# Second layer's self and neighbour products moved from fp32 to split fp16 operands, with a shared scale for the fused weights and no separate x1 staging

A Trainium2 kernel in raw Bass, reviewed for correctness before it was run.

## The reference

~~~python
import numpy as np
import jax
import jax.numpy as jnp
def _softmax(x, axis=-1):
    return jax.nn.softmax(x, axis=axis)
def _gelu(x):
    return jax.nn.gelu(x, approximate=True)
def _silu(x):
    return jax.nn.silu(x)
def _sigmoid(x):
    return jax.nn.sigmoid(x)
def _layernorm(x, axis=-1, eps=1e-05):
    m = jnp.mean(x, axis=axis, keepdims=True)
    v = jnp.var(x, axis=axis, keepdims=True)
    return (x - m) / jnp.sqrt(v + eps)
def _scatter_add(tgt, idx, src, axis=0):
    return tgt.at[idx].add(src)
def _segment_sum(src, seg, n):
    return jax.ops.segment_sum(src, seg, n)
kernel_name = 'mk_adj_resnorm_d2_adj_r2_df4b3c'
def setup_inputs(seed: int=0):
    np.random.seed(seed)
    _w = jnp.asarray
    def _rec_inputs():
        import jax
        import jax.numpy as jnp
        _gk = jax.random.key(seed)
        x = -0.0002928 + 1 * jax.random.normal(jax.random.fold_in(_gk, 1), (4096, 256), jnp.float32)
        _a = jax.random.bernoulli(jax.random.fold_in(_gk, 2), 0.00195312, (4096, 4096))
        adj = _a.astype(jnp.int32)
        return (x, adj)
    x, adj = _rec_inputs()
    def _L0_gnn_setup():
        import jax, jax.numpy as jnp
        import numpy as np
        EPS = 1e-08
        key = jax.random.key(seed)
        k1, k2, k3 = jax.random.split(key, 3)
        N, IN_DIM, OUT_DIM = (4096, 256, 256)
        h = jax.random.normal(k1, (N, IN_DIM), dtype=jnp.float32)
        adj = jax.random.randint(k2, (N, N), 0, 2, dtype=jnp.int32)
        W = jax.random.normal(k3, (OUT_DIM, IN_DIM), dtype=jnp.float32) * (1.0 / np.sqrt(IN_DIM))
        return {'h': h, 'adj': adj, 'W': W}
    _L0_gnn_all = _L0_gnn_setup()
    _L0_gnn_in = {k: v for k, v in _L0_gnn_all.items() if k in ('W',)}
    del _L0_gnn_all
    def _L1_gnn_setup():
        import jax, jax.numpy as jnp
        import numpy as np
        N, D_IN, D_OUT = (4096, 256, 256)
        key = jax.random.key(seed)
        ks = jax.random.split(key, 8)
        scale_in = 1.0 / np.sqrt(D_IN)
        scale_cat = 1.0 / np.sqrt(2 * D_OUT)
        return {'x': jax.random.normal(ks[0], (N, D_IN), dtype=jnp.float32), 'adj': jax.random.randint(ks[1], (N, N), 0, 2, dtype=jnp.int32), 'W_self': jax.random.uniform(ks[2], (D_IN, D_OUT), jnp.float32, -scale_in, scale_in), 'b_self': jax.random.uniform(ks[3], (D_OUT,), jnp.float32, -scale_in, scale_in), 'W_nb': jax.random.uniform(ks[4], (D_IN, D_OUT), jnp.float32, -scale_in, scale_in), 'b_nb': jax.random.uniform(ks[5], (D_OUT,), jnp.float32, -scale_in, scale_in), 'W_comb': jax.random.uniform(ks[6], (2 * D_OUT, D_OUT), jnp.float32, -scale_cat, scale_cat), 'b_comb': jax.random.uniform(ks[7], (D_OUT,), jnp.float32, -scale_cat, scale_cat)}
    _L1_gnn_all = _L1_gnn_setup()
    _L1_gnn_in = {k: v for k, v in _L1_gnn_all.items() if k in ('W_self', 'b_self', 'W_nb', 'b_nb', 'W_comb', 'b_comb')}
    del _L1_gnn_all
    return {'x': x, 'adj': adj, 'L0_gnn_W': _L0_gnn_in['W'], 'L1_gnn_W_self': _L1_gnn_in['W_self'], 'L1_gnn_b_self': _L1_gnn_in['b_self'], 'L1_gnn_W_nb': _L1_gnn_in['W_nb'], 'L1_gnn_b_nb': _L1_gnn_in['b_nb'], 'L1_gnn_W_comb': _L1_gnn_in['W_comb'], 'L1_gnn_b_comb': _L1_gnn_in['b_comb']}
def reference(x, adj, L0_gnn_W, L1_gnn_W_self, L1_gnn_b_self, L1_gnn_W_nb, L1_gnn_b_nb, L1_gnn_W_comb, L1_gnn_b_comb):
    import jax
    import jax.numpy as jnp
    def _L0_gnn_ref(h, adj, W):
        import jax, jax.numpy as jnp
        import numpy as np
        EPS = 1e-08
        Wh = h @ W.T
        N = Wh.shape[0]
        norms = jnp.linalg.norm(Wh, axis=1, keepdims=True)
        sim = Wh @ Wh.T / (norms * norms.T + EPS)
        mask = (adj > 0) | jnp.eye(N, dtype=bool)
        sim_masked = jnp.where(mask, sim, -jnp.inf)
        alpha = jax.nn.softmax(sim_masked, axis=1)
        return alpha @ Wh
    def _L1_gnn_ref(x, adj, W_self, b_self, W_nb, b_nb, W_comb, b_comb):
        import jax, jax.numpy as jnp
        import numpy as np
        N, D_IN, D_OUT = (4096, 256, 256)
        mask = (adj > 0).astype(x.dtype)
        deg = jnp.sum(mask, axis=1, keepdims=True)
        agg = mask @ x / jnp.maximum(deg, 1.0)
        self_f = x @ W_self + b_self
        nb_f = agg @ W_nb + b_nb
        combined = jnp.concatenate([self_f, nb_f], axis=-1)
        out = combined @ W_comb + b_comb
        return jax.nn.relu(out)
    x = _layernorm(x + _L0_gnn_ref(x, adj, L0_gnn_W), axis=-1)
    x = _layernorm(x + _L1_gnn_ref(x, adj, L1_gnn_W_self, L1_gnn_b_self, L1_gnn_W_nb, L1_gnn_b_nb, L1_gnn_W_comb, L1_gnn_b_comb), axis=-1)
    return x
_drawn_inputs = setup_inputs
def setup_inputs(seed=0):
    import zlib
    import numpy as np
    out = dict(_drawn_inputs(seed))
    spreads = {}
    factors = {'L1_gnn_b_self': 6.224, 'L1_gnn_b_nb': 5.27, 'L1_gnn_b_comb': 3.169}
    for name, (base, spread) in spreads.items():
        noise = np.random.default_rng([zlib.crc32(name.encode()), seed]).standard_normal(out[name].shape)
        drawn = base * np.exp(spread * noise) if base else spread * noise
        out[name] = jnp.asarray(drawn.astype(out[name].dtype))
    for name, factor in factors.items():
        out[name] = (out[name] * factor).astype(out[name].dtype)
    return out
~~~

## The kernel before

This version passed the check below.

Parts that the change does not touch are left out, as marked.

~~~python
import concourse.bass as bass
from concourse import mybir
from contextlib import ExitStack
import math
N, D, P = 4096, 256, 128
KD = D // P
NT = N // P
SUB = 4
SW = SUB * P
NS = N // SW
BITS = 8
NC = NT // BITS
UNITS = BITS // 2
UPS = NC * UNITS
QUARTER = N // 4
VW = 2 * D + 2
LOW = D + 2
LEAD = 3
RING = 2 * SUB
PACKED = ((1, 2, 2, 2), (1, 1, 1, 2), (1, 1, 1, 1), (1, 1, 1, 1), (0, 1, 1, 1), (0, 1, 1, 1), (0, 1, 1, 0), (0, 0, 0, 0))
EPS_SIM = 1e-8
EPS_LN = 1e-5
SIM_SCALE = 1024.0
VAL_TOP = 8192.0
X1_SCALE = 2048.0
WORD_BIAS = (2 ** BITS - 1) / 2.0
MASK_ONE = 2.0
EXP_BIAS = -1.0 + 13.0 * math.log(2.0)
def gnn_kernel(nc, x, adj, w0, w_self, b_self, w_nb, b_nb, w_comb, b_comb, out):
    f32, f16, bf16 = mybir.dt.float32, mybir.dt.float16, mybir.dt.bfloat16
    u16, u8, i32 = mybir.dt.uint16, mybir.dt.uint8, mybir.dt.int32
    ALU, ACT, AX = mybir.AluOpType, mybir.ActivationFunctionType, mybir.AxisListType
    ds = bass.ds
    ctx = ExitStack()
    with ctx:
        def sb(name, shape, dt):
            return ctx.enter_context(nc.sbuf_tensor(name, shape, dt))
        def sem(name):
            return ctx.enter_context(nc.semaphore(name))
        X = sb("X", [P, NT, D], f32)
# ... lines 41 to 58 left out
        diag2 = sb("diag2", [P, P], f16)
        square_junk = sb("square_junk", [P, SUB * D], u8)
        bcol = sb("bcol", [P, 2 * KD], f32)
        norm2 = sb("norm2", [P, NT], f32)
        rnorm = sb("rnorm", [P, SUB], f32)
        mixed = sb("mixed", [P, SUB, D], f32)
        minus_half = sb("minus_half", [P, SUB], f32)
        plus_half = sb("plus_half", [P, 1], f32)
        big = sb("big", [P, 4], f32)
        exp_bias = sb("exp_bias", [P, 1], f32)
        degree = sb("degree", [P, NT, 4], f32)
        rdeg = sb("rdeg", [P, NT], f32)
        rsum = sb("rsum", [P, SUB], f32)
        stats = sb("stats", [P, SUB, 6], f32)
        mean_sum, mean_gap, gap2, squares, mean = (
            sb(n, [P, SUB], f32) for n in ("mean_sum", "mean_gap", "gap2", "squares", "mean"))
        rstd = sb("rstd", [P, SUB], f32)
        stage = row_words[:, SUB:RING, :].rearrange("p t w -> p (t w)").bitcast(f32).rearrange(
            "p (t d) -> p t d", d=D)
# ... lines 78 to 91 left out
              for m in (mask_flat[:, 0:4 * SW], mirror_flat[:, 0:4 * SW])]
        unit = mask_flat[:, 4 * SW:8 * SW].bitcast(f16).rearrange("p (h t d) -> p h t d", h=2, t=SUB)
        x_stage = [stage[:, :, :], mirror_flat[:, 4 * SW:8 * SW].bitcast(f32).rearrange("p (t d) -> p t d", d=D)]
        mask16 = mask_flat.bitcast(f16).rearrange("p (b w) -> p b w", w=SW)
        mask_pairs = mask_flat.bitcast(f16).rearrange("p (q w) -> p q w", w=2 * SW)
        x1s = values
        Xc = X[:, :, :].rearrange("p (b c) d -> p c b d", c=NC)
        x1c = x1s[:, :, :].rearrange("p (b c) d -> p c b d", c=NC)
        late = similar[:, :, :, :].rearrange("p h k n -> p (h k n)").bitcast(f32)
        aggT = late[:, 0:1024].rearrange("p (k n) -> p k n", k=KD)
        x1T = late[:, 1024:2048].rearrange("p (t k n) -> p t k n", t=SUB, k=KD)
        feat = late[:, 2048:3072].rearrange("p (t d) -> p t d", d=D)
        result = late[:, 3072:4096].rearrange("p (t d) -> p t d", d=D)
        ps = ctx.enter_context(nc.psum_tensor("ps", [P, 8, 512], f32))
        ps_flat = ps[:, :, :].rearrange("p b w -> p (b w)")
        sim_ps = [ps_flat[:, 0:1024], ps_flat[:, 1024:2048]]
        word_ps = sim_ps[1].bitcast(bf16)
        wh_ps = [ps_flat[:, 1024:2048], ps_flat[:, 2048:3072]]
        out_ps = ps[:, 4:8, :]
        kept = nc.dram_tensor("kept_exps", (NS, NC, NS, NC, P, 2, P), f16, kind="Internal").ap()
# ... lines 112 to 116 left out
        w_t, w_tc = sem("w_transposed"), sem("w_copied")
        bc_done, fused, fused_copied = sem("bias_columns"), sem("weights_fused"), sem("fused_copied")
        xt_done, xt_copied = sem("x_transposed"), sem("x_copied")
        wh_done, wh_copied, sq_done = sem("wh_done"), sem("wh_copied"), sem("squares_done")
        n2_done, rn_done = sem("norm2_done"), sem("rnorm_done")
        unit_hi, unit_done = sem("unit_high"), sem("unit_done")
        ut_done, ut_copied = sem("unit_transposed"), sem("unit_copied")
        top_done, max_done, all_max, scale_done, vscale_done = (
            sem("row_max_done"), sem("max_done"), sem("all_max"), sem("scale_done"), sem("vscale_done"))
        vh_done, vl_done = sem("values_high"), sem("values_low")
        adj_ready = [sem("adj_ready0"), sem("adj_ready1")]
        signed, scaled, summed, packed = sem("signed"), sem("scaled"), sem("quarters_summed"), sem("rows_packed")
        kept_done = {b: sem(f"kept_done{b}") for b in range(1, NS)}
        mirror_ready = {b: sem(f"mirror_ready{b}") for b in range(NS - 1)}
        words_t, words_first, words_rest = sem("words_transposed"), sem("words_first"), sem("words_rest")
        unpacked, diag_done = sem("unpacked"), sem("diag_done")
        sims, exps, highs, lows, masked, attended = (
            sem("sims"), sem("exps"), sem("highs"), sem("lows"), sem("masked"), sem("attended"))
        rs_done, rs_scaled, attn_read = sem("rsum_done"), sem("rsum_scaled"), sem("attn_read")
# ... lines 136 to 145 left out
        block = ctx.enter_context(nc.Block())
        def since(eng, s, v):
            if not (isinstance(v, int) and v <= 0):
                eng.wait_ge(s, v)
# ... lines 150 to 197 left out
        VALUE_ORDER = [0] + list(range(NS - 1, 0, -1))
# ... lines 199 to 211 left out
        def _(sp):
            xv = x.rearrange("(t p) d -> p t d", p=P)
            def load_adj(tile, r):
                sp.dma_start(adj_in[:, r % 2, :],
                             adj[ds(tile * P, P), r * QUARTER:(r + 1) * QUARTER]).then_inc(adj_ready[r % 2], 16)
            def next_adj(tile, r):
                sp.wait_ge(signed, quarter(tile, r))
                load_adj(tile if r < 2 else tile + 1, (r + 2) % 4)
            def stage_x(g, odd):
                since(sp, xt_done, g - 1)
                sp.dma_start(x_stage[odd], xv[:, ds(g * SUB, SUB), :]).then_inc(staged[odd], 16)
            stage_x(0, 0)
            stage_x(1, 1)
# ... lines 225 to 233 left out
            def load_mirror(s, c, k):
                for kk in mirrored(s, k):
                    b = 2 * pair_of(k) + kk
                    user = last_mirror(s, c, k)
                    if user:
                        sp.wait_ge(masked, unit_at(*user) + 1)
                    sp.wait_ge(kept_done[s], 16 * NC * s)
                    sp.dma_start_transpose(
                        mirror_in[:, k % 2, kk, :, :],
                        kept[b, ds(c, 1), s, :, :, :, :].rearrange("o r p h n -> (o r p) (h n)")).then_inc(
                            mirror_ready[b], 16)
            def keep_exps(s, c, k):
                for kk in computed(s, k):
                    b = 2 * pair_of(k) + kk
                    if b > s:
                        sp.wait_ge(lows, computed_before(s, c, k) + 1)
                        sp.dma_start(kept[s, :, b, ds(c, 1), :, :, :].rearrange("t o p h n -> p t (o h n)"),
                                     exps_split[:, k % 2, kk, :, :, :].rearrange("p t h n -> p t (h n)")).then_inc(
                                         kept_done[b], 16)
            def traffic(s, c, c0):
                end = isinstance(c, int) and c == NC - 1
                if s == 0:
                    some = NT // NC
                    sp.dma_start(X[:, ds(c * some, some), :], xv[:, ds(c * some, some), :]).then_inc(x_in, 16)
                for k in range(UNITS):
                    for tile, q in quarters_packed(s, c, c0, k):
# ... lines 260 to 272 left out
                for c0, c1 in spans(s):
                    apart = c1 == NC or s == NS - 2
                    if c1 - apart - c0 == 1:
                        traffic(s, c0, c0)
                    elif c1 - apart > c0:
                        with sp.Fori(c0, c1 - apart) as c:
                            traffic(s, c, c0)
                    if apart:
                        traffic(s, c1 - 1, c0)
            def stage_x1(s):
                sp.dma_start(stage[:, :, :], X[:, ds(s * SUB, SUB), :]).then_inc(staged[0], 16)
            def store(s):
                sp.wait_ge(ln_done, NS + s + 1)
                sp.dma_start(out[ds(s * SW, SW), :].rearrange("(t p) d -> p t d", p=P),
                             result).then_inc(stored, 16)
            sp.wait_ge(ln_done, NS)
            stage_x1(0)
            with sp.Fori(1, NS) as s:
                sp.wait_ge(x1t_done, s)
                stage_x1(s)
                store(s - 1)
            store(NS - 1)
            sp.wait_ge(stored, 16 * NS)
        @block.gpsimd
        def _(pool):
            for t in (ident32, ident16, identb, diag2):
                nc.gpsimd.memset(t[:], 0.0)
            nc.gpsimd.memset(minus_half[:], -0.5)
            nc.gpsimd.memset(plus_half[:], 0.5)
            nc.gpsimd.memset(exp_bias[:], EXP_BIAS).then_inc(pool_step, 1)
            pool.wait_ge(pool_step, 1)
            for t, one in ((ident32, 1.0), (ident16, 1.0), (identb, 1.0), (diag2, MASK_ONE)):
                last = nc.gpsimd.affine_select(out=t[:], in_=t[:], compare_op=ALU.not_equal, fill=one, base=0,
                                               pattern=[[-1, P]], channel_multiplier=1)
            last.then_inc(consts, 1)
            with pool.Fori(0, NS) as g:
                pool.wait_ge(n2_done, g + 1)
                nc.gpsimd.tensor_tensor(out=rnorm[:], in0=rnorm[:], in1=minus_half[:], op=ALU.pow).then_inc(rn_done, 1)
            pool.wait_ge(max_done, 1)
            nc.gpsimd.partition_all_reduce(big[:, 1:2], big[:, 0:1], P, bass.bass_isa.ReduceOp.max).then_inc(all_max, 1)
            pool.wait_ge(all_max, 1)
            nc.gpsimd.tensor_tensor(out=big[:, 2:3], in0=big[:, 1:2], in1=minus_half[:, 0:1], op=ALU.pow)
            nc.gpsimd.tensor_tensor(out=big[:, 3:4], in0=big[:, 1:2], in1=plus_half[:], op=ALU.pow).then_inc(
                scale_done, 1)
            with pool.Fori(0, 2 * NS) as at:
                pool.wait_ge(var_done, at + 1)
                nc.gpsimd.tensor_tensor(out=rstd[:], in0=rstd[:], in1=minus_half[:], op=ALU.pow).then_inc(
                    rstd_done, 1)
        @block.tensor
        def _(pe):
            def transpose_weights(bank, w):
                for ko in range(KD):
                    for ki in range(KD):
                        last = nc.tensor.transpose(ps[:, bank, ki * D + ko * P:ki * D + (ko + 1) * P],
# ... lines 327 to 331 left out
            def transpose_x(g, odd):
                since(pe, xt_copied, g)
                pe.wait_ge(staged[odd], 8 * (g - odd) + 16)
                for t in range(SUB):
                    for k in range(KD):
# ... lines 337 to 444 left out
            def attention_tile(s):
# ... lines 446 to 452 left out
                if s == 0:
                    pe.wait_ge(fused_copied, 2)
                if not early:
                    transpose_words(s)
# ... lines 457 to 472 left out
            for k in range(UNITS - LEAD, UNITS):
                attend(NS - 1, NC - 1, k)
            def aggregate(s, c, bs=range(BITS), ready=None, start=None):
                first = isinstance(c, int) and c == 0 if start is None else start
                end = isinstance(c, int) and c == NC - 1
                for b in bs:
                    pe.wait_ge(mask_ready, BITS * (NC * s + c) + b + 1 if ready is None else ready)
                    for k in range(KD):
                        for h in range(2):
# ... lines 482 to 493 left out
                pe.wait_ge(x1_split, 2)
                aggregate(0, 1, most)
                pe.wait_ge(x1_split, 4)
                aggregate(0, 0, [BITS - 1])
                aggregate(0, 1, [BITS - 1])
                aggregate(0, 2)
                pe.wait_ge(x1_split, 5)
            def transpose_x1(s):
                since(pe, x1t_copied, s)
                pe.wait_ge(staged[0], 16 * (NS // 2 + s + 1))
                for t in range(SUB):
                    for k in range(KD):
                        at = 1024 + (t * KD + k) * P
                        last = nc.tensor.transpose(
                            ps_flat[:, at:at + P],
                            stage[:, t, k * P:(k + 1) * P], ident32[:])
                last.then_inc(x1t_done, 1)
            def own_features(s, tiles):
                pe.wait_ge(x1t_copied, s + 1)
                since(pe, feat_sum, SUB * s)
                for t in tiles:
                    for k in range(KD):
                        last = nc.tensor.matmul(ps[:, 4 + t, 0:D], x1T[:, t, k, :], M1[:, k, :],
                                                start=(k == 0), stop=(k == KD - 1))
                if tiles[-1] == SUB - 1:
                    last.then_inc(own_done, 1)
            def neighbour_features(s):
                pe.wait_ge(agg_copied, 2 * s + 2)
                pe.wait_ge(feat_b, s + 1)
                for t in range(SUB):
                    for k in range(KD):
                        last = nc.tensor.matmul(ps[:, 4 + t, D:2 * D], aggT[:, k, t * P:(t + 1) * P], M2[:, k, :],
                                                start=(k == 0), stop=(k == KD - 1))
                    last.then_inc(feat_done, 1)
            def finish_tile(s):
                transpose_x1(s)
                aggregate(s, NC - 1, range(BITS // 2))
                own_features(s, range(SUB // 2))
                aggregate(s, NC - 1, range(BITS // 2, BITS))
                own_features(s, range(SUB // 2, SUB))
            aggregate_first()
            finish_tile(0)
            with pe.Fori(1, NS) as s:
                pe.wait_ge(agg_copied, 2 * s)
                aggregate(s, 0)
                neighbour_features(s - 1)
                with pe.Fori(1, NC - 1) as c:
                    aggregate(s, c)
                finish_tile(s)
            neighbour_features(NS - 1)
        @block.scalar
        def _(act):
            def rows(w):
                return w.rearrange("(k p) d -> p k d", p=P)
            act.dma_start(w0_in, rows(w0)).then_inc(w0_ready, 16)
            for dst, w in ((wself_in, w_self), (wnb_in, w_nb)):
                act.dma_start(dst, rows(w)).then_inc(w_in, 16)
            act.dma_start(wcomb_in, rows(w_comb)).then_inc(wc_in, 16)
            for i, b in enumerate((b_self, b_nb)):
                for k in range(KD):
                    act.dma_start(bcol[:, KD * i + k:KD * i + k + 1],
                                  b[k * P:(k + 1) * P].rearrange("(p o) -> p o", o=1)).then_inc(wc_in, 16)
            act.dma_start(bcomb_in, b_comb.rearrange("(o d) -> o d", o=1).broadcast_to([P, D])).then_inc(wc_in, 16)
            for i, wT in enumerate((wselfT, wnbT)):
                act.wait_ge(w_t, 2 + i)
                nc.scalar.copy(wT, ps[:, 6 + i, :].rearrange("p (k d) -> p k d", k=KD)).then_inc(w_tc, 1)
            def keep_wh(g, odd):
                act.wait_ge(wh_done, g + 1)
# ... lines 562 to 568 left out
            def keep_unit(g):
                act.wait_ge(ut_done, g + 1)
                nc.scalar.copy(similar[:, :, :, ds(g * SW, SW)].rearrange("p h k n -> p (h k) n"),
                               ps_flat[:, 3072:4096].bitcast(f16).rearrange("p (a n) -> p a n", a=2 * KD)).then_inc(
                                   ut_copied, 1)
            def take_signs(tile, r):
                act.wait_ge(adj_ready[r % 2], 16 * (2 * tile + r // 2) + 16)
                since(act, summed, 3 * tile + (-1, 0, 1, 1)[r])
                nc.scalar.activation(signs[:, r % 2, :], adj_in[:, r % 2, :], ACT.Sign, bias=minus_half[:, 0:1],
                                     accum_out=degree[:, ds(tile, 1), r:r + 1].rearrange("p o h -> p (o h)")
                                     ).then_inc(signed, 1)
            act.wait_ge(consts, 1)
            for r in range(2):
# ... lines 582 to 589 left out
                    keep_unit(g - 1)
            take_signs(SUB - 1, 2)
            take_signs(SUB - 1, 3)
            keep_wh(NS - 1, 1)
            keep_unit(NS - 2)
            act.wait_ge(fused, 1)
            nc.scalar.copy(M1[:, :, :], ps[:, 2, :].rearrange("p (k d) -> p k d", k=KD))
            nc.scalar.copy(M2[:, :, :], ps[:, 3, :].rearrange("p (k d) -> p k d", k=KD)).then_inc(fused_copied, 1)
            keep_unit(NS - 1)
            def high_values(k):
                for _, g in value_groups(k):
                    nc.scalar.activation(values[:, g * SUB:(g + 1) * SUB, 0:D], Wh[:, g * SUB:(g + 1) * SUB, :],
                                         ACT.Copy, scale=big[:, 2:3]).then_inc(vh_done, 1)
            act.wait_ge(vscale_done, 1)
            high_values(0)
            def unit_exps(s, c, k):
                kks = computed(s, k)
                if not kks:
                    return
                f = computed_before(s, c, k)
                z = sim_ps[k % 2][:, kks[0] * SW:2 * SW]
                act.wait_ge(sims, f + 1)
                nc.scalar.activation(z, z, ACT.Exp, bias=exp_bias[:], scale=1.0 / SIM_SCALE ** 2).then_inc(exps, 1)
                act.wait_ge(exps, f + 1)
                since(act, masked, unit_at(s, c, k) - 1)
# ... lines 615 to 621 left out
            def iteration(s, c, c0, begin):
                for k in range(UNITS):
                    if begin and k == 0:
                        act.wait_ge(words_t, s + 1)
                        act.wait_ge(vl_done, NS if s else 1)
                        nc.scalar.activation(words[:, s, 0, :], word_ps[:, 0:SW], ACT.Copy, bias=WORD_BIAS,
                                             scale=0.5).then_inc(words_first, 1)
                    unit_exps(s, c, k)
                    if begin and s == 0 and k + 1 < UNITS:
# ... lines 631 to 633 left out
            def high_x1(c, b1):
                nc.scalar.mul(x1c[:, ds(c, 1), 0:b1, 0:D].rearrange("p o b d -> p (o b) d"),
                              Xc[:, ds(c, 1), 0:b1, :].rearrange("p o b d -> p (o b) d"), X1_SCALE).then_inc(x1_hi, 1)
            def last_iteration(c, c0):
                iteration(NS - 1, c, c0, False)
                act.wait_ge(attended, unit_at(NS - 1, c, 0))
                act.wait_ge(ln_done, NS - 1)
                high_x1(c - 1, BITS - 1)
            for s in range(NS):
                iteration(s, 0, 0, True)
                over_c(act, s, last_iteration if s == NS - 1 else lambda c, c0: iteration(s, c, c0, False))
            act.wait_ge(attended, UPS * NS)
            high_x1(NC - 1, BITS - 1)
            act.wait_ge(ln_done, NS)
            nc.scalar.mul(x1s[:, NT - SUB:NT, 0:D], X[:, NT - SUB:NT, :], X1_SCALE).then_inc(x1_hi, 1)
            def keep_layer_operands(s):
                act.wait_ge(x1t_done, s + 1)
                since(act, own_done, s)
                nc.scalar.copy(x1T, ps_flat[:, 1024:2048].rearrange("p (t k n) -> p t k n", t=SUB, k=KD)).then_inc(
                    x1t_copied, 1)
                act.wait_ge(mask_used, BITS * NC * (s + 1))
                since(act, feat_done, SUB * s)
                nc.scalar.mul(aggT[:, 0, :], ps[:, 0, :], 1.0 / (MASK_ONE * X1_SCALE)).then_inc(agg_copied, 1)
            keep_layer_operands(0)
            with act.Fori(1, NS) as s:
                keep_layer_operands(s)
        @block.vector
        def _(dve):
            dve.wait_ge(w_t, 1)
            nc.vector.tensor_copy(w0T, ps[:, 4, :].rearrange("p (k d) -> p k d", k=KD)).then_inc(w_tc, 1)
            nc.vector.memset(values[:, :, D:D + 2], 1.0)
            def copy_xt(g, odd):
                dve.wait_ge(xt_done, g + 1)
                since(dve, wh_done, g - 1)
                nc.vector.tensor_copy(xT[odd], ps_flat[:, 0:1024].rearrange("p (t k n) -> p t k n", t=SUB, k=KD)).then_inc(
                    xt_copied, 1)
            def guard_norms(g):
                dve.wait_ge(sq_done, g + 1)
                since(dve, unit_done, g)
                nc.vector.tensor_scalar(rnorm[:], norm2[:, ds(g * SUB, SUB)], EPS_SIM, 1.0 / SIM_SCALE ** 2,
                                        ALU.add, ALU.mult).then_inc(n2_done, 1)
            def split_units(g):
                dve.wait_ge(rn_done, g + 1)
# ... lines 677 to 688 left out
            def add_quarter(tile, r):
                if r == 0:
                    return
                dve.wait_ge(signed, quarter(tile, r))
                nc.vector.tensor_scalar(signs[:, r % 2, :], signs[:, r % 2, :], float(4 ** r), None,
                                        ALU.mult).then_inc(scaled, 1)
                dve.wait_ge(scaled, 4 * tile + r)
                since(dve, summed, 3 * tile + r - 1)
# ... lines 697 to 699 left out
                nc.vector.tensor_tensor(out=all_sums, in0=signs[:, 0, :] if r == 1 else all_sums,
                                        in1=signs[:, r % 2, :], op=ALU.add).then_inc(summed, 1)
            def finish_row(tile, slot):
                dve.wait_ge(summed, 3 * tile + 3)
                nc.vector.tensor_scalar(weighed[:, 1, :], weighed[:, 1, :], 2.0, None, ALU.mult).then_inc(scaled, 1)
                dve.wait_ge(scaled, 4 * tile + 4)
                nc.vector.tensor_tensor(out=row_words[:, ds(slot, 1), :].rearrange("p o w -> p (o w)"),
                                        in0=weighed[:, 0, :], in1=weighed[:, 1, :], op=ALU.add).then_inc(packed, 1)
            def quarter_words(tile, r):
                add_quarter(tile, r)
# ... lines 710 to 735 left out
            dve.wait_ge(sq_done, NS)
            nc.vector.tensor_reduce(out=big[:, 0:1], in_=norm2[:], op=ALU.max, axis=AX.X).then_inc(top_done, 1)
            dve.wait_ge(top_done, 1)
            nc.vector.tensor_scalar(big[:, 0:1], big[:, 0:1], EPS_SIM, None, ALU.add).then_inc(max_done, 1)
            split_units(NS - 1)
            quarter_words(SUB - 1, 3)
            dve.wait_ge(fused, 1)
            nc.vector.tensor_tensor(out=bias[:], in0=ps[:, 4, 0:D], in1=bcomb_in, op=ALU.add).then_inc(
                fused_copied, 1)
            dve.wait_ge(scale_done, 1)
            nc.vector.tensor_scalar(big[:, 2:3], big[:, 2:3], VAL_TOP, None, ALU.mult)
            nc.vector.tensor_scalar(big[:, 3:4], big[:, 3:4], 1.0 / VAL_TOP, None, ALU.mult).then_inc(vscale_done, 1)
            dve.wait_ge(vscale_done, 1)
            def low_values(k):
                for at, g in value_groups(k):
                    dve.wait_ge(vh_done, at + 1)
                    nc.vector.scalar_tensor_tensor(values[:, g * SUB:(g + 1) * SUB, LOW:LOW + D],
                                                   Wh[:, g * SUB:(g + 1) * SUB, :], big[:, 2:3],
                                                   values[:, g * SUB:(g + 1) * SUB, 0:D],
                                                   ALU.mult, ALU.subtract).then_inc(vl_done, 1)
            low_values(0)
            def unpack(s, c, k):
                n = unit_at(s, c, k)
                since(dve, masked, n - (UNITS - 1))
                w = words[:, s, ds(c, 1), :].rearrange("p a w -> p (a w)")
                for b in (2 * pair_of(k), 2 * pair_of(k) + 1):
                    last = nc.vector.tensor_scalar(mask[:, b, :], w, 14 - b, 0x4000,
                                                   ALU.logical_shift_left, ALU.bitwise_and)
                last.then_inc(unpacked, 1)
                if s // 2 == pair_of(k):
                    dve.wait_ge(unpacked, n + 1)
                    own = mask16[:, s, ds(c * P, P)]
                    nc.vector.tensor_tensor(out=own, in0=own, in1=diag2[:], op=ALU.max).then_inc(diag_done, 1)
            def unit_low(s, c, k):
                kks = computed(s, k)
# ... lines 771 to 775 left out
                nc.vector.tensor_tensor(out=split[:, :, 1, :], in0=z, in1=split[:, :, 0, :],
                                        op=ALU.subtract).then_inc(lows, 1)
            def unit_mask(s, c, k):
                n = unit_at(s, c, k)
# ... lines 780 to 800 left out
            def read_attention(s):
# ... lines 802 to 806 left out
                dve.wait_ge(rs_done, s + 1)
                nc.vector.tensor_scalar(rsum[:], rsum[:], big[:, 3:4], None, ALU.mult).then_inc(rs_scaled, 1)
                dve.wait_ge(rs_scaled, s + 1)
                for t in range(SUB):
                    row = X[:, ds(SUB * s + t, 1), :].rearrange("p o d -> p (o d)")
                    nc.vector.scalar_tensor_tensor(mixed[:, t, :], out_ps[:, t, 0:D], rsum[:, t:t + 1], row,
                                                   ALU.mult, ALU.add).then_inc(attn_read, 1)
            def moments_of(tiles, at):
                since(dve, ln_done, at)
                for t in range(SUB):
                    last = nc.vector.bn_stats(stats[:, t, :], tiles(t))
                last.then_inc(st_done, 1)
                dve.wait_ge(st_done, at + 1)
                even, odd = stats[:, :, 0:3], stats[:, :, 3:6]
                nc.vector.tensor_tensor(out=mean_sum[:], in0=even[:, :, 1], in1=odd[:, :, 1], op=ALU.add)
                nc.vector.tensor_tensor(out=mean_gap[:], in0=even[:, :, 1], in1=odd[:, :, 1], op=ALU.subtract)
                nc.vector.tensor_tensor(out=squares[:], in0=even[:, :, 2], in1=odd[:, :, 2],
                                        op=ALU.add).then_inc(parts_done, 1)
                dve.wait_ge(parts_done, 2 * at + 1)
                nc.vector.tensor_scalar(mean[:], mean_sum[:], 0.5, None, ALU.mult)
                nc.vector.tensor_tensor(out=gap2[:], in0=mean_gap[:], in1=mean_gap[:], op=ALU.mult)
                nc.vector.tensor_scalar(squares[:], squares[:], 1.0 / D, EPS_LN, ALU.mult, ALU.add).then_inc(
                    parts_done, 1)
                dve.wait_ge(parts_done, 2 * at + 2)
                nc.vector.scalar_tensor_tensor(rstd[:], gap2[:], 0.25, squares[:], ALU.mult, ALU.add).then_inc(
                    var_done, 1)
            def normalise(dst, tiles, at):
                dve.wait_ge(rstd_done, at + 1)
                for t in range(SUB):
                    last = nc.vector.tensor_scalar(dst(t), tiles(t), mean[:, t:t + 1], rstd[:, t:t + 1],
                                                   ALU.subtract, ALU.mult)
                last.then_inc(ln_done, 1)
            def x_tile(s):
                return lambda t: X[:, ds(SUB * s + t, 1), :].rearrange("p o d -> p (o d)")
            def mixed_tile(t):
                return mixed[:, t, :]
            def iteration(s, c, c0, finish):
                for k in range(UNITS):
# ... lines 845 to 847 left out
                    if finish and k == 0:
                        nc.vector.tensor_scalar(words[:, s, 1:NC, :].rearrange("p c w -> p (c w)"),
                                                word_ps[:, SW:NC * SW], 0.5, WORD_BIAS,
                                                ALU.mult, ALU.add).then_inc(words_rest, 1)
                    unit_low(s, c, k)
                    unit_mask(s, c, k)
# ... lines 854 to 866 left out
            def slot_base(s, c0, tile):
                t = tile if isinstance(tile, int) else tiles_packed(s, c0, c0)[0]
                return t - t % RING
            def low_x1(c, b1, at):
                dve.wait_ge(x1_hi, at)
                place = x1c[:, ds(c, 1), 0:b1, :].rearrange("p o b w -> p (o b) w")
                nc.vector.scalar_tensor_tensor(place[:, :, LOW:LOW + D],
                                               Xc[:, ds(c, 1), 0:b1, :].rearrange("p o b d -> p (o b) d"), X1_SCALE,
                                               place[:, :, 0:D], ALU.mult, ALU.subtract).then_inc(x1_split, 1)
            def last_iteration(c, c0):
                iteration(NS - 1, c, c0, False)
                low_x1(c - 1, BITS - 1, c)
            for s in range(NS):
                iteration(s, 0, 0, True)
                over_c(dve, s, last_iteration if s == NS - 1 else lambda c, c0: iteration(s, c, c0, False))
            def unpack_late(s, c, bs=range(BITS), used=None):
                w = words[:, ds(s, 1), ds(c, 1), :].rearrange("p o a w -> p (o a w)")
                for b in bs:
                    since(dve, mask_used, BITS * (NC * s + c - 1) + b + 1 if used is None else used)
                    nc.vector.tensor_scalar(mask[:, b, :], w, 14 - b, 0x4000,
                                            ALU.logical_shift_left, ALU.bitwise_and).then_inc(mask_ready, 1)
            dve.wait_ge(signed, 4 * NT)
            nc.vector.tensor_reduce(out=rdeg[:], in_=degree[:], op=ALU.add, axis=AX.X).then_inc(deg_sum, 1)
            dve.wait_ge(deg_sum, 1)
            nc.vector.tensor_scalar(rdeg[:], rdeg[:], 0.5, N / 2.0, ALU.mult, ALU.add).then_inc(deg_max, 1)
            dve.wait_ge(deg_max, 1)
            nc.vector.tensor_scalar(rdeg[:], rdeg[:], 1.0, None, ALU.max).then_inc(deg_max, 1)
            dve.wait_ge(deg_max, 2)
            nc.vector.reciprocal(rdeg[:], rdeg[:]).then_inc(rdeg_done, 1)
            dve.wait_ge(masked, UPS * NS)
            unpack_late(0, 0)
            read_attention(NS - 1)
            dve.wait_ge(attn_read, SUB * NS)
            moments_of(mixed_tile, NS - 1)
            unpack_late(0, 1, range(BITS // 2))
            normalise(x_tile(NS - 1), mixed_tile, NS - 1)
            unpack_late(0, 1, range(BITS // 2, BITS - 1))
            dve.wait_ge(ln_done, NS)
            dve.wait_ge(x1_hi, NC + 1)
            nc.vector.scalar_tensor_tensor(x1s[:, NT - SUB:NT, LOW:LOW + D], X[:, NT - SUB:NT, :], X1_SCALE,
                                           x1s[:, NT - SUB:NT, 0:D], ALU.mult, ALU.subtract).then_inc(x1_split, 1)
            low_x1(NC - 1, BITS - 1, NC)
            unpack_late(0, 1, [BITS - 1], 2 * BITS - 1)
            unpack_late(0, 2)
            unpack_late(0, 3)
            def keep_aggregate(s):
                dve.wait_ge(mask_used, BITS * NC * (s + 1))
                since(dve, feat_done, SUB * s)
                nc.vector.tensor_scalar(aggT[:, 1, :], ps[:, 1, :], 1.0 / (MASK_ONE * X1_SCALE), None,
                                        ALU.mult).then_inc(agg_copied, 1)
            def bias_features(s):
                dve.wait_ge(own_done, s + 1)
                since(dve, ln_done, NS + s)
                nc.vector.tensor_tensor(out=feat, in0=ps[:, 4:8, 0:D],
                                        in1=bias[:].rearrange("p (o d) -> p o d", o=1).broadcast_to([P, SUB, D]),
                                        op=ALU.add).then_inc(feat_b, 1)
            def sum_features(s):
                dve.wait_ge(feat_b, s + 1)
                for t in range(SUB + 1):
                    if t < SUB:
                        dve.wait_ge(feat_done, SUB * s + t + 1)
                        nc.vector.scalar_tensor_tensor(feat[:, t, :], ps[:, 4 + t, D:2 * D],
                                                       rdeg[:, ds(SUB * s + t, 1)], feat[:, t, :],
                                                       ALU.mult, ALU.add).then_inc(feat_sum, 1)
                    if t > 0:
                        dve.wait_ge(feat_sum, SUB * s + t)
                        last = nc.vector.scalar_tensor_tensor(feat[:, t - 1, :], feat[:, t - 1, :], 0.0,
                                                              X[:, ds(SUB * s + t - 1, 1), :].rearrange("p o d -> p (o d)"),
# ... lines 935 to 957 left out
_INS = ['x', 'adj', 'L0_gnn_W', 'L1_gnn_W_self', 'L1_gnn_b_self', 'L1_gnn_W_nb', 'L1_gnn_b_nb',
        'L1_gnn_W_comb', 'L1_gnn_b_comb']
def kernel(**inputs):
# ... lines 961 to 966 left out
    for name in _INS:
        a = _np.ascontiguousarray(inputs[name])
        arrays[f"in_{name}_dram"] = a
        args.append(nc.dram_tensor(f"in_{name}_dram", a.shape, _mybir.dt.from_np(a.dtype), kind="ExternalInput").ap())
    args.append(nc.dram_tensor("out_0_dram", (N, D), _mybir.dt.float32, kind="ExternalOutput").ap())
# ... lines 972 to 975 left out
~~~

## The change

The fused weights M1 and M2, the layer input and the neighbour aggregate are each split into an fp16 high part and an fp16 remainder. Each product becomes three fp16 matmuls (high·high, high·low, low·high) accumulated in fp32. M1 and M2 share one scale, derived from their largest per-partition sum of squares, and it is undone in `bias_features` and in `rdeg`. The transposes read the split already held in `x1s`, so the SP staging of X goes away, and the split weights reuse the first half of `adj_in` once all adjacency has been consumed.

~~~diff
--- before.py
+++ after.py
@@ -18,8 +18,9 @@
 LEAD = 3
 RING = 2 * SUB
 PACKED = ((1, 2, 2, 2), (1, 1, 1, 2), (1, 1, 1, 1), (1, 1, 1, 1), (0, 1, 1, 1), (0, 1, 1, 1), (0, 1, 1, 0), (0, 0, 0, 0))
 EPS_SIM = 1e-8
+EPS_M = 1e-30
 EPS_LN = 1e-5
 SIM_SCALE = 1024.0
 VAL_TOP = 8192.0
 X1_SCALE = 2048.0
@@ -64,8 +65,10 @@
         mixed = sb("mixed", [P, SUB, D], f32)
         minus_half = sb("minus_half", [P, SUB], f32)
         plus_half = sb("plus_half", [P, 1], f32)
         big = sb("big", [P, 4], f32)
+        msum = sb("msum", [P, 2], f32)
+        mscale = sb("mscale", [P, 4], f32)
         exp_bias = sb("exp_bias", [P, 1], f32)
         degree = sb("degree", [P, NT, 4], f32)
         rdeg = sb("rdeg", [P, NT], f32)
         rsum = sb("rsum", [P, SUB], f32)
@@ -97,10 +100,11 @@
         x1s = values
         Xc = X[:, :, :].rearrange("p (b c) d -> p c b d", c=NC)
         x1c = x1s[:, :, :].rearrange("p (b c) d -> p c b d", c=NC)
         late = similar[:, :, :, :].rearrange("p h k n -> p (h k n)").bitcast(f32)
-        aggT = late[:, 0:1024].rearrange("p (k n) -> p k n", k=KD)
-        x1T = late[:, 1024:2048].rearrange("p (t k n) -> p t k n", t=SUB, k=KD)
+        aggT = late[:, 0:1024].bitcast(f16).rearrange("p (h k n) -> p h k n", h=2, k=KD)
+        x1T = late[:, 1024:2048].bitcast(f16).rearrange("p (h k n) -> p h k n", h=2, k=KD)
+        Ms = adj_in[:, 0, :].bitcast(f16).rearrange("p (m h k d) -> p m h k d", m=2, h=2, k=KD)
         feat = late[:, 2048:3072].rearrange("p (t d) -> p t d", d=D)
         result = late[:, 3072:4096].rearrange("p (t d) -> p t d", d=D)
         ps = ctx.enter_context(nc.psum_tensor("ps", [P, 8, 512], f32))
         ps_flat = ps[:, :, :].rearrange("p b w -> p (b w)")
@@ -122,8 +126,12 @@
         unit_hi, unit_done = sem("unit_high"), sem("unit_done")
         ut_done, ut_copied = sem("unit_transposed"), sem("unit_copied")
         top_done, max_done, all_max, scale_done, vscale_done = (
             sem("row_max_done"), sem("max_done"), sem("all_max"), sem("scale_done"), sem("vscale_done"))
+        msq_done, m_steps, msum_done, msum_all, mpow_done, mscale_done, m_hi, m_split = (
+            sem("m_squares_done"), sem("m_steps"), sem("m_sums_done"), sem("m_sums_all"), sem("m_powers_done"), sem("mscale_done"),
+            sem("m_high"), sem("m_split"))
+        agg_hi, agg_hi1 = sem("agg_high"), sem("agg_high1")
         vh_done, vl_done = sem("values_high"), sem("values_low")
         adj_ready = [sem("adj_ready0"), sem("adj_ready1")]
         signed, scaled, summed, packed = sem("signed"), sem("scaled"), sem("quarters_summed"), sem("rows_packed")
         kept_done = {b: sem(f"kept_done{b}") for b in range(1, NS)}
@@ -278,21 +286,14 @@
                         with sp.Fori(c0, c1 - apart) as c:
                             traffic(s, c, c0)
                     if apart:
                         traffic(s, c1 - 1, c0)
-            def stage_x1(s):
-                sp.dma_start(stage[:, :, :], X[:, ds(s * SUB, SUB), :]).then_inc(staged[0], 16)
             def store(s):
                 sp.wait_ge(ln_done, NS + s + 1)
                 sp.dma_start(out[ds(s * SW, SW), :].rearrange("(t p) d -> p t d", p=P),
                              result).then_inc(stored, 16)
-            sp.wait_ge(ln_done, NS)
-            stage_x1(0)
-            with sp.Fori(1, NS) as s:
-                sp.wait_ge(x1t_done, s)
-                stage_x1(s)
-                store(s - 1)
-            store(NS - 1)
+            with sp.Fori(0, NS) as s:
+                store(s)
             sp.wait_ge(stored, 16 * NS)
         @block.gpsimd
         def _(pool):
             for t in (ident32, ident16, identb, diag2):
@@ -313,8 +314,15 @@
             pool.wait_ge(all_max, 1)
             nc.gpsimd.tensor_tensor(out=big[:, 2:3], in0=big[:, 1:2], in1=minus_half[:, 0:1], op=ALU.pow)
             nc.gpsimd.tensor_tensor(out=big[:, 3:4], in0=big[:, 1:2], in1=plus_half[:], op=ALU.pow).then_inc(
                 scale_done, 1)
+            pool.wait_ge(msum_done, 1)
+            nc.gpsimd.partition_all_reduce(mscale[:, 1:2], mscale[:, 0:1], P, bass.bass_isa.ReduceOp.max).then_inc(
+                msum_all, 1)
+            pool.wait_ge(msum_all, 1)
+            nc.gpsimd.tensor_tensor(out=mscale[:, 2:3], in0=mscale[:, 1:2], in1=plus_half[:], op=ALU.pow)
+            nc.gpsimd.tensor_tensor(out=mscale[:, 1:2], in0=mscale[:, 1:2], in1=minus_half[:, 0:1],
+                                    op=ALU.pow).then_inc(mpow_done, 1)
             with pool.Fori(0, 2 * NS) as at:
                 pool.wait_ge(var_done, at + 1)
                 nc.gpsimd.tensor_tensor(out=rstd[:], in0=rstd[:], in1=minus_half[:], op=ALU.pow).then_inc(
                     rstd_done, 1)
@@ -499,43 +507,44 @@
                 aggregate(0, 2)
                 pe.wait_ge(x1_split, 5)
             def transpose_x1(s):
                 since(pe, x1t_copied, s)
-                pe.wait_ge(staged[0], 16 * (NS // 2 + s + 1))
+                dst = ps_flat[:, 1024:2048].bitcast(f16)
+                for h in range(2):
+                    for k in range(KD):
+                        for t in range(SUB):
+                            at = (h * KD + k) * SW + t * P
+                            col = (LOW if h else 0) + k * P
+                            last = nc.tensor.transpose(
+                                dst[:, at:at + P],
+                                x1s[:, ds(SUB * s + t, 1), col:col + P].rearrange("p o n -> p (o n)"), ident16[:])
+                last.then_inc(x1t_done, 1)
+            def times_m(out, operand, t, m):
+                terms = [(ho, hm, k) for ho, hm in ((0, 0), (0, 1), (1, 0)) for k in range(KD)]
+                for i, (ho, hm, k) in enumerate(terms):
+                    last = nc.tensor.matmul(out, operand[:, ho, k, t * P:(t + 1) * P], Ms[:, m, hm, k, :],
+                                            start=(i == 0), stop=(i == len(terms) - 1))
+                return last
+            def own_features(s):
+                pe.wait_ge(x1t_copied, s + 1)
+                pe.wait_ge(m_split, 1)
+                since(pe, feat_sum, SUB * s)
                 for t in range(SUB):
-                    for k in range(KD):
-                        at = 1024 + (t * KD + k) * P
-                        last = nc.tensor.transpose(
-                            ps_flat[:, at:at + P],
-                            stage[:, t, k * P:(k + 1) * P], ident32[:])
-                last.then_inc(x1t_done, 1)
-            def own_features(s, tiles):
-                pe.wait_ge(x1t_copied, s + 1)
-                since(pe, feat_sum, SUB * s)
-                for t in tiles:
-                    for k in range(KD):
-                        last = nc.tensor.matmul(ps[:, 4 + t, 0:D], x1T[:, t, k, :], M1[:, k, :],
-                                                start=(k == 0), stop=(k == KD - 1))
-                if tiles[-1] == SUB - 1:
-                    last.then_inc(own_done, 1)
+                    last = times_m(ps[:, 4 + t, 0:D], x1T, t, 0)
+                last.then_inc(own_done, 1)
             def neighbour_features(s):
-                pe.wait_ge(agg_copied, 2 * s + 2)
+                pe.wait_ge(agg_copied, s + 1)
                 pe.wait_ge(feat_b, s + 1)
                 for t in range(SUB):
-                    for k in range(KD):
-                        last = nc.tensor.matmul(ps[:, 4 + t, D:2 * D], aggT[:, k, t * P:(t + 1) * P], M2[:, k, :],
-                                                start=(k == 0), stop=(k == KD - 1))
-                    last.then_inc(feat_done, 1)
+                    times_m(ps[:, 4 + t, D:2 * D], aggT, t, 1).then_inc(feat_done, 1)
             def finish_tile(s):
                 transpose_x1(s)
-                aggregate(s, NC - 1, range(BITS // 2))
-                own_features(s, range(SUB // 2))
-                aggregate(s, NC - 1, range(BITS // 2, BITS))
-                own_features(s, range(SUB // 2, SUB))
+                aggregate(s, NC - 1)
+                own_features(s)
             aggregate_first()
             finish_tile(0)
             with pe.Fori(1, NS) as s:
-                pe.wait_ge(agg_copied, 2 * s)
+                pe.wait_ge(agg_copied, s)
                 aggregate(s, 0)
                 neighbour_features(s - 1)
                 with pe.Fori(1, NC - 1) as c:
                     aggregate(s, c)
@@ -595,8 +604,13 @@
             act.wait_ge(fused, 1)
             nc.scalar.copy(M1[:, :, :], ps[:, 2, :].rearrange("p (k d) -> p k d", k=KD))
             nc.scalar.copy(M2[:, :, :], ps[:, 3, :].rearrange("p (k d) -> p k d", k=KD)).then_inc(fused_copied, 1)
             keep_unit(NS - 1)
+            act.wait_ge(fused_copied, 1)
+            for i, M in enumerate((M1, M2)):
+                last = nc.scalar.activation(square_junk[:, i * KD * D:(i + 1) * KD * D], M[:, :, :].rearrange("p k d -> p (k d)"),
+                                            ACT.Square, accum_out=msum[:, i:i + 1])
+            last.then_inc(msq_done, 1)
             def high_values(k):
                 for _, g in value_groups(k):
                     nc.scalar.activation(values[:, g * SUB:(g + 1) * SUB, 0:D], Wh[:, g * SUB:(g + 1) * SUB, :],
                                          ACT.Copy, scale=big[:, 2:3]).then_inc(vh_done, 1)
@@ -640,21 +654,27 @@
                 act.wait_ge(ln_done, NS - 1)
                 high_x1(c - 1, BITS - 1)
             for s in range(NS):
                 iteration(s, 0, 0, True)
+                if s == NS - 1:
+                    act.wait_ge(signed, 4 * NT)
+                    act.wait_ge(mscale_done, 1)
+                    for i, M in enumerate((M1, M2)):
+                        last = nc.scalar.activation(Ms[:, i, 0, :, :], M[:, :, :], ACT.Copy, scale=mscale[:, 1:2])
+                    last.then_inc(m_hi, 1)
                 over_c(act, s, last_iteration if s == NS - 1 else lambda c, c0: iteration(s, c, c0, False))
             act.wait_ge(attended, UPS * NS)
             high_x1(NC - 1, BITS - 1)
             act.wait_ge(ln_done, NS)
             nc.scalar.mul(x1s[:, NT - SUB:NT, 0:D], X[:, NT - SUB:NT, :], X1_SCALE).then_inc(x1_hi, 1)
             def keep_layer_operands(s):
                 act.wait_ge(x1t_done, s + 1)
                 since(act, own_done, s)
-                nc.scalar.copy(x1T, ps_flat[:, 1024:2048].rearrange("p (t k n) -> p t k n", t=SUB, k=KD)).then_inc(
-                    x1t_copied, 1)
+                nc.scalar.copy(x1T, ps_flat[:, 1024:2048].bitcast(f16).rearrange(
+                    "p (h k n) -> p h k n", h=2, k=KD)).then_inc(x1t_copied, 1)
                 act.wait_ge(mask_used, BITS * NC * (s + 1))
                 since(act, feat_done, SUB * s)
-                nc.scalar.mul(aggT[:, 0, :], ps[:, 0, :], 1.0 / (MASK_ONE * X1_SCALE)).then_inc(agg_copied, 1)
+                nc.scalar.mul(aggT[:, 0, 0, :], ps[:, 0, :], 1.0 / (MASK_ONE * X1_SCALE)).then_inc(agg_hi, 1)
             keep_layer_operands(0)
             with act.Fori(1, NS) as s:
                 keep_layer_operands(s)
         @block.vector
@@ -753,8 +773,12 @@
                                                    Wh[:, g * SUB:(g + 1) * SUB, :], big[:, 2:3],
                                                    values[:, g * SUB:(g + 1) * SUB, 0:D],
                                                    ALU.mult, ALU.subtract).then_inc(vl_done, 1)
             low_values(0)
+            dve.wait_ge(msq_done, 1)
+            nc.vector.tensor_reduce(out=mscale[:, 0:1], in_=msum[:], op=ALU.max, axis=AX.X).then_inc(m_steps, 1)
+            dve.wait_ge(m_steps, 1)
+            nc.vector.tensor_scalar(mscale[:, 0:1], mscale[:, 0:1], EPS_M, None, ALU.add).then_inc(msum_done, 1)
             def unpack(s, c, k):
                 n = unit_at(s, c, k)
                 since(dve, masked, n - (UNITS - 1))
                 w = words[:, s, ds(c, 1), :].rearrange("p a w -> p (a w)")
@@ -877,8 +901,19 @@
                 iteration(NS - 1, c, c0, False)
                 low_x1(c - 1, BITS - 1, c)
             for s in range(NS):
                 iteration(s, 0, 0, True)
+                if s == NS - 1:
+                    dve.wait_ge(mpow_done, 1)
+                    nc.vector.tensor_scalar(mscale[:, 1:2], mscale[:, 1:2], VAL_TOP, None, ALU.mult)
+                    nc.vector.tensor_scalar(mscale[:, 3:4], mscale[:, 2:3], 1.0 / (VAL_TOP * X1_SCALE), None, ALU.mult)
+                    nc.vector.tensor_scalar(mscale[:, 0:1], mscale[:, 2:3], 1.0 / VAL_TOP, None,
+                                            ALU.mult).then_inc(mscale_done, 1)
+                    dve.wait_ge(m_hi, 1)
+                    for i, M in enumerate((M1, M2)):
+                        last = nc.vector.scalar_tensor_tensor(Ms[:, i, 1, :, :], M[:, :, :], mscale[:, 1:2],
+                                                              Ms[:, i, 0, :, :], ALU.mult, ALU.subtract)
+                    last.then_inc(m_split, 1)
                 over_c(dve, s, last_iteration if s == NS - 1 else lambda c, c0: iteration(s, c, c0, False))
             def unpack_late(s, c, bs=range(BITS), used=None):
                 w = words[:, ds(s, 1), ds(c, 1), :].rearrange("p o a w -> p (o a w)")
                 for b in bs:
@@ -892,8 +927,10 @@
             dve.wait_ge(deg_max, 1)
             nc.vector.tensor_scalar(rdeg[:], rdeg[:], 1.0, None, ALU.max).then_inc(deg_max, 1)
             dve.wait_ge(deg_max, 2)
             nc.vector.reciprocal(rdeg[:], rdeg[:]).then_inc(rdeg_done, 1)
+            dve.wait_ge(rdeg_done, 1)
+            nc.vector.tensor_scalar(rdeg[:], rdeg[:], mscale[:, 0:1], None, ALU.mult).then_inc(rdeg_done, 1)
             dve.wait_ge(masked, UPS * NS)
             unpack_late(0, 0)
             read_attention(NS - 1)
             dve.wait_ge(attn_read, SUB * NS)
@@ -911,16 +948,22 @@
             unpack_late(0, 3)
             def keep_aggregate(s):
                 dve.wait_ge(mask_used, BITS * NC * (s + 1))
                 since(dve, feat_done, SUB * s)
-                nc.vector.tensor_scalar(aggT[:, 1, :], ps[:, 1, :], 1.0 / (MASK_ONE * X1_SCALE), None,
-                                        ALU.mult).then_inc(agg_copied, 1)
+                unscale = 1.0 / (MASK_ONE * X1_SCALE)
+                nc.vector.tensor_scalar(aggT[:, 0, 1, :], ps[:, 1, :], unscale, None, ALU.mult).then_inc(agg_hi1, 1)
+                dve.wait_ge(agg_hi, s + 1)
+                nc.vector.scalar_tensor_tensor(aggT[:, 1, 0, :], ps[:, 0, :], unscale, aggT[:, 0, 0, :],
+                                               ALU.mult, ALU.subtract)
+                dve.wait_ge(agg_hi1, s + 1)
+                nc.vector.scalar_tensor_tensor(aggT[:, 1, 1, :], ps[:, 1, :], unscale, aggT[:, 0, 1, :],
+                                               ALU.mult, ALU.subtract).then_inc(agg_copied, 1)
             def bias_features(s):
                 dve.wait_ge(own_done, s + 1)
                 since(dve, ln_done, NS + s)
-                nc.vector.tensor_tensor(out=feat, in0=ps[:, 4:8, 0:D],
-                                        in1=bias[:].rearrange("p (o d) -> p o d", o=1).broadcast_to([P, SUB, D]),
-                                        op=ALU.add).then_inc(feat_b, 1)
+                nc.vector.scalar_tensor_tensor(feat, ps[:, 4:8, 0:D], mscale[:, 3:4],
+                                               bias[:].rearrange("p (o d) -> p o d", o=1).broadcast_to([P, SUB, D]),
+                                               ALU.mult, ALU.add).then_inc(feat_b, 1)
             def sum_features(s):
                 dve.wait_ge(feat_b, s + 1)
                 for t in range(SUB + 1):
                     if t < SUB:
~~~

## The check

The check is the build for the chip, then a run in the instruction-level simulator with its race detector on. The run must end, and the outputs must be finite and agree with the reference within bounds. The ways it can end:

A. it passes
B. a data race: two accesses to the same memory (SBUF, PSUM or DRAM) that nothing orders, a PSUM bank conflict among them
C. a semaphore race: a wait that different increments can meet, or an increment or clear that is not ordered with a wait and can change what the wait sees
D. deadlock or hang: instructions wait on each other for ever, whether the build finds the cycle, the simulator stops, or the run times out
E. NaN or inf turns up in an output or on the way
F. wrong values: finite, but they differ from the reference by more than the check allows
G. a read of memory that was never written or still holds another tile's data, or an access out of bounds
H. the build refuses the kernel: no space, an operand or instruction that the hardware rules do not allow, or a check of the builder such as low-precision accumulation
I. the chip stops the program with an error

## The review, before the run

**Weight preparation on ACT (highest risk).** ACT copies M1 and M2 out of PSUM, and the M2 copy ends with `.then_inc(fused_copied, 1)`. The new squares read M1 and M2 on the same engine after `act.wait_ge(fused_copied, 1)`.

`fused_copied` has a second producer. DVE's `bias` add out of `ps[:, 4, 0:D]` also ends with `.then_inc(fused_copied, 1)`. Both producers are released by `fused >= 1`, and no visible line orders one after the other.

The total is 2 and the old consumer waits for 2 (`pe.wait_ge(fused_copied, 2)`), so it never mattered which came first. A wait for 1 can be met by DVE's increment while ACT's M2 copy is still in flight.

`keep_unit(NS - 1)` lies between the copies and the wait. It waits on `ut_done`, which follows DVE's `split_units(NS - 1)` and needs neither M copy. In likely timing ACT's increment lands first, so the values would be right, but the wait is ambiguous. The rest of the change avoids this: `agg_hi` belongs to ACT, while `agg_hi1` and `agg_copied` belong to DVE.

**Pool powers.** The first pow reads `mscale[:, 1:2]`. The second overwrites it in place with no wait between. This is a same-engine write after read on the same partitions. Elsewhere the code guards such pairs (`since(dve, ln_done, at)`, `since(dve, unit_done, g)`), so a strict detector might object. It comes later than the ACT wait.

**mscale chain.** `msq_done`, `m_steps`, `msum_done`, `msum_all`, `mpow_done`, `mscale_done`, `m_hi` and `m_split` each have one producer and are waited for at their full count. DVE's reads of columns 0, 1 and 3 follow through `m_hi`. Safe.

**square_junk.** The halves 0:512 and 512:1024 are disjoint. The earlier squares are ordered through `sq_done`, `n2_done`, `rn_done`, `unit_done` and `ut_done`. Safe.

**Ms in `adj_in[:, 0, :]`.** 1024 int32 words give 2048 fp16, which is 2·2·2·256. PACKED sums to 28 tiles plus 4 early ones, 32 in all, with none at s=7. ACT's `signed >= 4 * NT` covers every load and read. Safe.

**x1 transposes.** The old `staged` wait is gone. `pe.wait_ge(x1_split, 5)` replaces it: three splits in the last iterations, the tail tiles, then `low_x1(NC - 1)`, making 5. The output is 2048 fp16 over banks 2 and 3, all fp16 as in the unit transposes. `x1t_copied` and `own_done` protect reuse.

**Aggregate.** DVE reads bank 0 only after `agg_hi >= s + 1`, so ACT and DVE do not share a bank. `agg_copied` now counts one per tile, matching waits of `s` and `s + 1`, and it implies ACT's read has finished. `feat_done >= SUB * s` protects `aggT`.

**Banks 4–7.** `own_features` waits for `feat_sum >= SUB * s`. `neighbour_features` waits for `feat_b`. Safe.

**Liveness.** ACT's wait for `mscale_done` and DVE's for `m_hi` both come after each engine's iteration 0 of s=7, so no cycle forms. SP's loop waits for `NS + s + 1`, which normalisation reaches. Pool handles the new scale before its rstd loop, and `msum_done` does not depend on that loop.

**rdeg.** The second `rdeg_done` increment follows a wait for 1. Later DVE waits such as `ln_done >= NS` order its readers.

**Numerics.** Each scaled M entry is at most 8192. Normalised X times 2048 stays near 10^4, under fp16's limit. Unscaling by root/(VAL_TOP·X1_SCALE) and root/VAL_TOP matches the two products. Only low·low is dropped, about 2^-22 relative.

**Build.** About 24 bytes per partition and ten semaphores are added. The operand forms repeat ones already used, and each new DVE instruction has at most one PSUM tensor input.

Least trust: `act.wait_ge(fused_copied, 1)`.

Chances: A 20%, B 15%, C 56%, D 2%, E 1%, F 2%, G 1%, H 3%, I 0%.

Forecast: C.

## The result

The version failed with a semaphore race.

~~~text
SemaphoreRace: Activation (I-6899) waits for semaphore $113 fused_copied >= 1, which can be met by Activation (I-6895) (incremented it to 1) and also by DVE (I-8272) (incremented it to 2): on hardware the wait may pass after either.
~~~

## The repair

A later version passed the same check. Against the failing version:

~~~diff
--- before.py
+++ after.py
@@ -599,19 +599,19 @@
                     keep_unit(g - 1)
             take_signs(SUB - 1, 2)
             take_signs(SUB - 1, 3)
             keep_wh(NS - 1, 1)
             keep_unit(NS - 2)
             act.wait_ge(fused, 1)
             nc.scalar.copy(M1[:, :, :], ps[:, 2, :].rearrange("p (k d) -> p k d", k=KD))
             nc.scalar.copy(M2[:, :, :], ps[:, 3, :].rearrange("p (k d) -> p k d", k=KD)).then_inc(fused_copied, 1)
             keep_unit(NS - 1)
-            act.wait_ge(fused_copied, 1)
+            act.wait_ge(fused_copied, 2)
             for i, M in enumerate((M1, M2)):
                 last = nc.scalar.activation(square_junk[:, i * KD * D:(i + 1) * KD * D], M[:, :, :].rearrange("p k d -> p (k d)"),
                                             ACT.Square, accum_out=msum[:, i:i + 1])
             last.then_inc(msq_done, 1)
             def high_values(k):
                 for _, g in value_groups(k):
                     nc.scalar.activation(values[:, g * SUB:(g + 1) * SUB, 0:D], Wh[:, g * SUB:(g + 1) * SUB, :],
                                          ACT.Copy, scale=big[:, 2:3]).then_inc(vh_done, 1)
             act.wait_ge(vscale_done, 1)
~~~

## Why

`fused_copied` has two producers. On ACT, the copy of M2 ends with `.then_inc(fused_copied, 1)`. On DVE, the add that writes `bias[:]` from `ps[:, 4, 0:D]` also ends with `.then_inc(` `fused_copied, 1)`. Each engine stands behind its own `wait_ge(fused, 1)`, so one event on the tensor engine releases both. No printed line puts one copy before the other.

In the version before the change, the printed waiter was `pe.wait_ge(fused_copied, 2)`. Two is the sum of both increments, so their order did not matter.

The change adds, on ACT after `keep_unit(NS - 1)`, the line `act.wait_ge(fused_copied, 1)`. It is there so that the two `ACT.Square` activations read finished M1 and M2. The number 1 counts increments, though, and does not say whose. If ACT's copy increments first, the wait passes for the intended reason. If DVE's add increments first, the wait passes while nothing has been said about the M2 copy.

The message reports exactly this. In the simulated run Activation (I-6895) raised the semaphore to 1 and DVE (I-8272) raised it to 2, while Activation (I-6899) waited for `>= 1`. The checker objects because the other order would meet the wait just as well.

DVE's earlier work does not close the gap. Before its add it runs `split_units(NS - 1)` and `quarter_words(SUB - 1, 3)`. The visible wait on ACT in the second is on `signed`, which `take_signs(SUB - 1, 3)` supplies, and ACT issues that before the M copies. So it cannot prove that those copies are done.

The repair is the single line `act.wait_ge(fused_copied, 2)`. There is one increment from each producer, so 2 can be reached only after both have fired, in either order. The wait now always implies that the M2 copy has completed. That is a cure, not a way to quiet the check: the dependency that the squares need is contained in what the wait proves.

It adds no cycle. DVE's add needs `fused` and earlier work, and nothing that ACT issues after this wait; the repaired version ran to its end and passed. The price is that ACT now also waits for the bias add, which the squares do not need. A semaphore for the M copies alone would avoid that (not run).

Every other line of the change is the same in the version that passed. The split operands, the reuse of `adj_in`, the removed staging, the new counts of `agg_copied` and the in-place power on `mscale` therefore had nothing to do with the failure.

What the evidence does not settle is whether DVE's increment could really arrive first on hardware.

## On a chip

The ambiguity is real on a chip, since engines are unsynchronised; if DVE's increment came first, the wait would give ACT no proof that M2 had landed, and the VectorE page of the Trainium skill reports stale data in same-engine reads that directly follow the write with no semaphore between. The copy in `keep_unit(NS - 1)` stands between, and by the code stale sums would only spoil a scale that is later undone with the same value, so visible harm (lost precision or fp16 overflow) is possible but not shown by any run.

## The review in hindsight

The review was right, and the tool's message names the same wait. The deciding step was looking for every producer of a semaphore that the new wait reuses: "`fused_copied` has a second producer." It then set the total of 2 against the old consumer's wait for 2 and the new wait for 1. Its guess that ACT's increment lands first also agrees with the message, where Activation brings the value to 1.

One suspicion was not borne out by this check. On the in-place power over `mscale[:, 1:2]` it wrote that "a strict detector might object". The later version keeps that line unchanged and passed. The review did rank it below the ACT wait.

## What to carry to other kernels

When a change adds a wait on an existing semaphore, list every instruction on every engine that increments it before choosing the count. If several engines increment it and nothing orders them, a wait for less than their sum may be met without the particular increment that the reader needs. Wait for the full total, as the repair did, after checking that none of those increments depends on the waiter, or give the producer its own semaphore. An old waiter that takes the full total does not make a partial count safe for a new waiter.
